# A change to a kernel

A Trainium2 kernel in raw Bass. Each change is traced through the code before it is run; then its result is given, and at the end why.

## The inputs

From the reference program:

~~~python
kernel_name = 'mk_adaln_d1_jaxref_r4_91c680'
~~~

The reference program's inputs, by name, type and shape:

~~~text
L0_attn_x: float32 [16, 512, 256]
L0_attn_Wq: float32 [512, 256]
L0_attn_Wkv_down: float32 [64, 256]
L0_attn_Wk_up: float32 [512, 64]
L0_attn_Wv_up: float32 [512, 64]
L0_attn_Wo: float32 [256, 512]
L0_ffn_Wr: float32 [256, 8]
L0_ffn_br: float32 [8]
L0_ffn_W1: float32 [8, 256, 1024]
L0_ffn_b1: float32 [8, 1024]
L0_ffn_W2: float32 [8, 1024, 256]
L0_ffn_b2: float32 [8, 256]
L0_ffn_gamma: float32 [256]
L0_ffn_beta: float32 [256]
L0_ffn_token_mask: int32 [4, 512]
L0_c: float32 [16, 256]
L0_wmod: float32 [256, 1536]
~~~

## The kernel

This version passes the check below. Parts that the changes do not touch are left out, as marked.

~~~python
import math
# ... lines 2 to 8 stand in the diff
NB, T, D = 16, 512, 256
H, R = 8, 64
KC = D // P
TC = T // P
NT = NB * T
NCH = NT // P
E, F = 8, 1024
CAP = -(-NT * 5 // (E * 4))
BLK = 256
SPARES = BLK
EPS = 1e-5
# ... lines 20 to 26 stand in the diff
class Stream:
    def __init__(self, sem, per, step, base):
        self.sem, self.per, self.step, self.base = sem, per, step, base
    def done(self, ins):
        ins.then_inc(self.sem, self.step)
    def wait(self, eng, b, k):
        value = b * (self.per * self.step) + (k + 1) * self.step + self.base
        if not isinstance(value, int) or value > self.base:
            eng.wait_ge(self.sem, value)
def start(eng, streams):
    for stream in streams:
        if stream.base:
            eng.sem_inc(stream.sem, stream.base)
# ... lines 40 to 43 left out
        self.sem, self.parity = sem, parity
    def done(self, ins):
        ins.then_inc(self.sem, 16)
    def wait(self, eng, b):
        eng.wait_ge(self.sem, b * 8 + (16 - 8 * self.parity))
class Chain:
    def __init__(self, eng, sem):
        self.eng, self.sem, self.n = eng, sem, 0
# ... lines 52 to 59 left out
def build_program(nc, ap, out):
    top = ExitStack()
    with top:
        def sb(name, shape, dt=F32, ctx=top):
            return ctx.enter_context(nc.sbuf_tensor(name, shape, dt))
        def sem(name, ctx=top):
            return ctx.enter_context(nc.semaphore(name))
        PS = top.enter_context(nc.psum_tensor("PS", [P, 8, 512], F32))
        h2_dram = nc.dram_tensor("h2_rows", [NT + SPARES, D + E], F32).ap()
        acc_dram = nc.dram_tensor("acc_rows", [NT + SPARES, D], F32).ap()
        mod_dram = nc.dram_tensor("mod_rows", [NB, 5, D], F32).ap()
        m = dict(PS=PS, h2_dram=h2_dram, acc_dram=acc_dram, mod_dram=mod_dram)
        m["X1"] = sb("X1", [P, NCH, D])
        m["IDENT"] = sb("IDENT", [P, P])
        m["LOGITS"] = sb("LOGITS", [P, NCH, E])
        m["SAME"], m["LOWER"] = sb("SAME", [P, P]), sb("LOWER", [P, P])
        for k, shape in (("RANK8", [P, E]), ("IOT", [P, P]), ("SPARE", [P, E * CAP // P]), ("TOK1", [P, 2, NCH]), ("ECOL", [P, 1]),
                         ("PIDX", [P, 1]), ("LOW8", [P, 1]), ("NEED", [P, BASE - 1]), ("NBLEV", [P, NBLV]),
                         ("LEVEL", [P, NDIG, BASE]), ("STEP", [P, NDIG, BASE]), ("MOVE", [P, NDIG, BASE])):
            m[k] = sb(k, shape)
        with ExitStack() as attn:
            def sba(name, shape, dt=F32):
                return sb(name, shape, dt, attn)
            for k, shape, dt in (
# ... lines 84 to 88 left out
                    ("SA", [P, KC, NB], F32), ("CA1", [P, KC, NB], F32),
                    ("K2", [P, 2, T], F32R), ("Q2", [P, H, T], F32R),
# ... lines 91 to 94 left out
        m["GBG"], m["s_gbg"] = sb("GBG", [P, NB, D]), sem("tgbg")
        m["INFO"], m["GATEp"] = sb("INFO", [1, 3 * E + 2], I32), sb("GATEp", [P, 7])
        m["s_w1"], m["s_w2"], m["s_b"] = Stream(sem("fw1"), 1, 16, 0), Stream(sem("fw2"), 1, 16, 0), sem("fb")
        with nc.Block() as block:
            with ExitStack() as kept:
                def sbk(name, shape, dt=F32):
                    return sb(name, shape, dt, kept)
                m["IDX"] = sbk("IDX", [P, E * CAP // P], U32)
# ... lines 103 to 111 left out
def attention(nc, ap, m, sem, sb):
    PS, IDENT, X1, LOGITS = m["PS"], m["IDENT"], m["X1"], m["LOGITS"]
    AH, AL, DH, DL, GH, GL, WR, BR = (m[k] for k in ("AH", "AL", "DH", "DL", "GH", "GL", "WR", "BR"))
    x_rows = ap["L0_attn_x"].rearrange("b (c p) n -> p (b c) n", p=P)
    NHI, NLO = sb("NHI", [P, KC, T], F32R), sb("NLO", [P, KC, T], F32R)
    MODB = sb("MODB", [P, 4, D])
    K1, K2 = sb("K1", [P, 2, T], F32R), m["K2"]
    V1, ONE = m["V1"], m["ONE"]
    Q1, Q2 = sb("Q1", [P, H, T], F32R), m["Q2"]
    NMAX, MROW = sb("NMAX", [P, 2, 2 * TC]), sb("MROW", [2 * TC, P], F32R)
    PF, SF = sb("PF", [P, 2 * TC, T]), sb("SF", [P, 2, 2, T])
    SPAN = (NB - 4) * TC * D
    def late(offset, *shape, rows=P):
        size = math.prod(shape)
        assert offset + size <= SPAN
        flat = X1[0:rows, 4 * TC:NCH, :].rearrange("p c n -> p (c n)")[:, offset:offset + size]
        if len(shape) == 2:
            return flat.rearrange("p (j n) -> p j n", j=shape[0])
        return flat
    WQ, WK, WD = late(0, H, D, rows=R), late(2048, H, R, rows=R), late(2560, D, rows=R)
    C, SG, ST = late(2816, D, rows=NB), late(3072, D, rows=NB), late(3328, KC, NB)
    DIFF, DIFM = late(3360, P).bitcast(I32), late(3488, P).bitcast(I32)
# ... lines 134 to 140 stand in the diff
    modt_ps = PS[:, 1, 0:4 * NB].rearrange("p (j b) -> p j b", j=4)
    wdt_ps = PS[:, 2, 0:KC * R].rearrange("p (k r) -> p k r", k=KC)
    def pair_ps(j):
        return PS[:, 3 * (j // 2), (j % 2) * D:(j % 2 + 1) * D]
    s_c, s_wmt, s_wa, s_wm, s_wo, s_gb, s_wr = (sem(x) for x in ("s_c", "s_wmt", "s_wa", "s_wm", "s_wo", "s_gb", "s_wr"))
    s_id, s_zero, s_const, s_keypad, s_pad, s_diff, s_mask = (sem(x) for x in ("s_id", "s_zero", "s_const", "s_keypad", "s_pad", "s_diff", "s_mask"))
# ... lines 147 to 151 left out
    XF, RDEN = sb("XF", [P, T]), sb("RDEN", [P, T // 32])
    XH, XL = sb("XH", [P, H // 2, T], F32R), sb("XL", [P, H // 2, T], F32R)
    XN1, H2 = sb("XN1", [P, TC, D]), sb("H2", [P, TC, D])
    LTF = sb("LTF", [P, T])
    YT = sb("YT", [P, 2, D])
    NF, H2T = sb("NF", [P, KC, T]), sb("H2T", [P, TC, KC, P])
# ... lines 158 to 162 left out
    def S(name, per, step=1, base=1):
        streams.append(Stream(sem(name), per, step, base))
# ... lines 165 to 180 left out
    s_mdma, m["s_h2out"] = S("mdma", H // 2, 16), S("h2out", 2, 16)
    s_h2out = m["s_h2out"]
    def st_bank(n):
        return PS[:, n % 2, :]
    def mx_bank(n):
        return PS[:, 2 + n % 2, :]
    def num_bank(p):
        return PS[:, 4 + p % 2, :]
# ... lines 189 to 218 left out
    def exists(b):
        return not isinstance(b, int) or 0 <= b < NB
    def job_bank(job):
        return PS[:, 6 + banks[job], :]
    def final(b):
        return isinstance(b, int) and b == NB - 1
    final_den, FINAL_PROJ = mx_bank(0), (0, 1, 3, 4)
    s_hmul2, s_hadd2 = sem("hmul2"), sem("hadd2")
    def proj_bank(b, job):
        return PS[:, FINAL_PROJ[job[1]], :] if final(b) else job_bank(job)
# ... lines 229 to 242 left out
    def batches(eng, body, first=3, looped=NB - 6):
# ... lines 244 to 249 left out
        for b in range(first + looped, NB + 2):
            body(b, b % 2)
    with nc.Block() as block:
        @block.sync
        def _(sp):
            def load_x(b, par, row):
                sp.dma_start(X1[:, bass.ds(row, TC), :], x_rows[:, bass.ds(row, TC), :]
                             ).then_inc(s_xin[par].sem, 16)
# ... lines 258 to 268 left out
            for j, name in enumerate(("L0_ffn_gamma", "L0_ffn_beta")):
                sp.dma_start(GB[:, j, :], ap[name].partition_broadcast(NB)).then_inc(s_gb, 16)
# ... lines 271 to 273 left out
            for row in range(NT, NT + SPARES, P):
                sp.dma_start(m["h2_dram"][row:row + P, :], ZERO).then_inc(s_out, 16)
                sp.dma_start(m["acc_dram"][row:row + P, :], ZERO[:, 0:D]).then_inc(s_out, 16)
            def body(b, par):
                if not (isinstance(b, int) and b == -2) and exists(b + 3):
                    row = snap(sp, (b + 3) * TC)
                    s_stat[0].wait(sp, b + 1, 2 * TC - 1)
                    load_x(b + 3, 1 - par, row)
                for n in range(UNITS):
# ... lines 283 to 297 left out
                    for _, pb in due((MOD_AT,), b, n):
                        row = snap(sp, pb)
                        s_gbb.wait(sp, pb - 1, TC - 1)
                        sp.dma_start(MODB[:, :, :], m["mod_dram"][bass.ds(row, 1), 0:4, :].rearrange("a j n -> (a j) n").partition_broadcast(P)
                                     ).then_inc(s_modin[(par - MOD_AT // UNITS) % 2].sem, 16)
            batches(sp, body)
        @block.gpsimd
        def _(pool):
            pool.memset(IDENT[:, :], 0.0).then_inc(s_id, 1)
            pool.wait_ge(s_id, 1)
            pool.affine_select(out=IDENT[:, :], in_=IDENT[:, :], compare_op=ALU.not_equal, fill=1.0, base=0,
                               pattern=[[-1, P]], channel_multiplier=1).then_inc(s_id, 1)
# ... lines 310 to 314 left out
            pool.iota(DIFF, pattern=[[1, P]], base=P, channel_multiplier=-1).then_inc(s_diff, 1)
# ... lines 316 to 318 left out
            def norm_scale(b):
# ... lines 320 to 322 left out
                cols, k, st = slice(0 if new else TC, 2 * TC if old else TC), scale_of(b), s_norm
                mean, var = MV[:, cols, 0], MV[:, cols, 1]
                v, y, t, nmr = (x[:, cols] for x in (NV, NY, NTMP, NB1))
                eps, half, one5, neg1 = (x[:, cols] for x in (EPSC, HALF, ONE5, NEG1))
# ... lines 327 to 363 left out
            def routing_constants():
                n = [0]
                def link(ins):
                    ins.then_inc(s_rc, 1)
                    n[0] += 1
                    pool.wait_ge(s_rc, n[0])
                f32 = dict(allow_small_or_imprecise_dtypes=True)
                RANK8, IOT, SPARE, TOK1, NEED, NBLEV = (m[x] for x in ("RANK8", "IOT", "SPARE", "TOK1", "NEED", "NBLEV"))
                LEVEL, STEP, MOVE = (m[x] for x in ("LEVEL", "STEP", "MOVE"))
                link(pool.iota(RANK8[:, :], pattern=[[-1, E]], base=E, channel_multiplier=0, **f32))
                link(pool.iota(ECOLI, pattern=[[0, 1]], base=0, channel_multiplier=1))
                link(pool.iota(m["PIDX"][:, :], pattern=[[0, 1]], base=0, channel_multiplier=1, **f32))
# ... lines 376 to 388 stand in the diff
                link(pool.tensor_tensor(COUNT, COUNT, SIGN, ALU.mult))
                link(pool.memset(MID2[:, :, 0:BY_DVE + 1], 0.0))
                for half in range(2):
                    link(pool.memset(MID2[:, half, BY_DVE + 1:], 0.5 * weight(NDIG // 2 * (half + 1) - 1)))
                link(pool.memset(NEED[:, 0:BY_DVE], float(CAP)))
                link(pool.memset(NEED[:, BY_DVE:], float(2 * CAP - NT)))
                for j, blocks in enumerate((0, 0, 2, 3, 4)):
                    link(pool.memset(NBLEV[:, j:j + 1], float(2 * blocks * BLK - NT)))
                for d in range(NDIG):
                    link(pool.tensor_scalar(STEP[:, d, :], SIGN, weight(d), None, ALU.mult))
                    link(pool.tensor_scalar(LEVEL[:, d, :], COUNT, weight(d), None, ALU.mult))
                for half in range(2):
                    rows = slice(NDIG // 2 * half, NDIG // 2 * (half + 1))
                    link(pool.tensor_tensor(LEVEL[:, rows, :], LEVEL[:, rows, :],
                                            MID2[:, half:half + 1, :].broadcast_to([P, NDIG // 2, BASE]), ALU.add))
# ... lines 404 to 407 left out
            def body(b, par):
                for n in range(UNITS):
# ... lines 410 to 420 left out
                    for job in [x for x in ORDER if x[0] == "n1t" and (at_slot(x) + LAG["n1t"]) % UNITS == n]:
                        idx, jb = job[1], b + job[2]
                        if exists(jb):
                            s_nhi.wait(pool, jb, idx)
                            s_q.wait(pool, jb - 1, 3)
                            s_nlo.done(pool.tensor_tensor(NLO[:, idx, :], NF[:, idx, :], NHI[:, idx, :].bitcast(F32),
                                                          ALU.subtract))
                    if n % 8 == (XH_AT + 1) % 8:
                        xb, p = unit(b, n - XH_AT - 1)
                        p = p // 8
                        if exists(xb) and not (final(xb) and p == H // 2 - 1):
                            s_xhi.wait(pool, xb, p)
                            s_proj.wait(pool, xb - 1, TC - 1)
                            s_xlo.done(pool.tensor_tensor(XL[:, p, :], XF[:, :], XH[:, p, :].bitcast(F32), ALU.subtract))
# ... lines 435 to 448 left out
            s_xn2.wait(pool, NB - 1, TC - 1)
            for c in range(TC):
                add_beta(NB - 1, c)
        @block.scalar
        def _(act):
# ... lines 454 to 456 left out
            for j in range(2):
                act.activation(DH[:, :, j * R:(j + 1) * R], wdt_ps, ACT.Copy).then_inc(s_aset, 1)
            act.activation(C[:, 0:1], C[:, 1:2], ACT.Exp)
            def body(b, par):
                for n in range(UNITS):
                    at = (b, n) if isinstance(b, int) else None
                    if at == (-1, 8):
                        act.wait_ge(s_pset, A_DONE)
                        for k in range(KC):
                            act.activation(AH[:, k, :], PS[:, 4 + k, :], ACT.Copy, scale=float(R) ** -0.5).then_inc(s_aset, 1)
                        act.wait_ge(s_dset, SA_DONE)
                    if at == (-1, 12):
                        act.wait_ge(s_pset, WOT_T)
                        for j in range(2):
                            act.activation(WOT[:, 2 * j:2 * j + 2, :], PS[:, 3 * j, :].rearrange("p (j n) -> p j n", j=2),
                                           ACT.Copy).then_inc(s_aset, 1)
                    if at == (-1, 13):
                        act.wait_ge(s_pset, G_DONE)
                        for j in range(2):
                            act.activation(GH[:, 2 * j:2 * j + 2, :], PS[:, 3 * j, :].rearrange("p (j n) -> p j n", j=2),
                                           ACT.Copy).then_inc(s_aset, 1)
                    if at == (-1, 26):
                        act.wait_ge(s_pset, MODS)
                        for j, raw in ((0, PS[0:NB, 1, 0:D]), (2, PS[0:NB, 1, D:2 * D]), (1, PS[0:NB, 0, 0:D]), (4, PS[0:NB, 0, D:2 * D])):
                            act.activation(MR[:, j, :], raw, ACT.Copy).then_inc(s_aset, 1)
# ... lines 482 to 486 left out
                    for job, odds in [(job, odds) for job in ORDER for odds, lag in ACTS.get(job[0], ()) if (at_slot(job) + lag) % UNITS == n]:
# ... lines 488 to 493 left out
                        jp = (par + off) % 2
                        if kind == "mrow":
                            s_mt.wait(act, jb, idx)
                            s_mdma.wait(act, jb, idx - 1)
                            s_mrow.done(act.activation(MROW[:, :], bank[0:2 * TC, 0:P], ACT.Copy))
                        elif kind == "q":
                            s_q.wait(act, jb, idx)
                            s_st.wait(act, jb - 1, 8 * idx + 7)
                            for odd in odds:
                                for half in range(2):
                                    s_qhi.done(act.activation(Q1[half * R:(half + 1) * R, 2 * idx + odd, :],
                                                              bank[odd * R:(odd + 1) * R, :], ACT.Copy))
                        elif kind == "lat":
                            s_lat.wait(act, jb, 0)
                            s_st.wait(act, jb - 2, UNITS - 1)
                            s_latc.done(act.activation(K1[0:R, jp, :], bank[0:R, :], ACT.Copy))
                            s_vt.wait(act, jb - 1, 0)
                            s_latc.done(act.activation(LTF[:, :], bank, ACT.Copy))
                            s_latc.wait(act, jb, 0)
                            s_latc.done(act.activation(K2[0:R, jp, :], K1[0:R, jp, :].bitcast(F32), ACT.Copy))
                        elif kind == "vt":
                            s_vt.wait(act, jb, 0)
                            s_pv.wait(act, jb - 2, TC * (H // 2) - 1)
                            s_v.done(act.activation(V1[:, jp, :, :],
                                                      bank.rearrange("p (c r) -> p c r", c=TC)[:, :, 0:R], ACT.Copy))
                        elif kind == "n1t":
                            s_n1t.wait(act, jb, idx)
                            s_nlo.wait(act, jb - 1, idx)
                            s_nf.done(act.activation(NF[:, idx, :], bank, ACT.Identity,
                                                     bias=m["SA"][:, idx, bass.ds(jb, 1)], scale=m["CA1"][:, idx, bass.ds(jb, 1)]))
# ... lines 524 to 541 left out
                    for c, pb in due(XN2_AT, b, n):
                        s_norm.wait(act, scale_of(pb + 1), NORM_OPS - 1)
                        s_h2out.wait(act, pb - 1, 1)
# ... lines 545 to 556 left out
        def _(dve):
# ... lines 558 to 642 left out
            def body(b, par):
                pb, pp, nb = b - 1, 1 - par, b + 2
                for n in range(UNITS):
# ... lines 646 to 719 left out
                    for c, nb in due([x - 2 * UNITS for x in STAT_AT], b, n) if at is None or b != -1 else [(c, 1) for c in range(TC) if n == 13]:
                        if c == 0:
                            s_xin[par].wait(dve, nb)
# ... lines 723 to 725 left out
        def _(pe):
# ... lines 727 to 770 left out
            def body(b, par):
                for n in range(UNITS):
# ... lines 773 to 800 left out
                    if exists(tb):
                        (p, odd, c), kp = split(u), (par + (n + 1) // UNITS) % 2
# ... lines 803 to 808 left out
                        keys = slice(c * P, (c + 1) * P)
# ... lines 810 to 812 left out
                    if exists(tb):
                        h, c, kp = u // TC, u % TC, (par + (n + AHEAD) // UNITS) % 2
# ... lines 815 to 819 left out
                    for job in JOBS.get(n, []):
# ... lines 821 to 826 left out
                        jp = (par + off) % 2
# ... lines 828 to 830 left out
                        elif kind == "q":
                            s_nhi.wait(pe, jb, KC - 1)
                            s_nlo.wait(pe, jb, KC - 1)
                            cols = slice(2 * idx * R, 2 * (idx + 1) * R)
                            for k in range(KC):
                                last = hi_lo_matmul(pe, bank, (AH[:, k, cols], AL[:, k, cols]),
# ... lines 837 to 877 left out
                    if n % 4 == PV_AT % 4:
                        tb, u = unit(b, n - PV_AT)
                        if exists(tb):
                            p, vp = u // 8, (par + (n - PV_AT) // UNITS) % 2
# ... lines 882 to 912 left out
def route(nc, ap, m, sem, sb, block):
    PS, IDENT, LOGITS = m["PS"], m["IDENT"], m["LOGITS"]
    NS = NCH // TC
    SLOTC = E * CAP // P
    RING = 8
    STEPS = 2 * NCH // RING
    FAR = 4.0 * NT
    EQ, OH1, OH2, L2 = (sb(x, [P, NCH, E]) for x in ("EQ", "OH1", "OH2", "L2"))
    KEY = sb("KEY", [P, TC, NS, E])
    M1, M2, I1, I2, EX, W1, W2, DEN = (sb(x, [P, NCH]) for x in ("M1", "M2", "I1", "I2", "EX", "W1", "W2", "DENr"))
    HI, LO, LOW, SGN, EQT, RANK, SEL, SCAN, DST, ZT = (
        sb(x, [P, T]) for x in ("HI", "LO", "LOW", "SGN", "EQT", "RANK", "SEL", "SCAN", "DST", "ZT"))
    SAME, LOWER, ONES, BEFORE = m["SAME"], m["LOWER"], sb("ONES", [P, P]), sb("BEFORE", [P, P])
    RANK8, IOT, SPARE, TOK1, ECOL, PIDX, LOW8 = (m[x] for x in ("RANK8", "IOT", "SPARE", "TOK1", "ECOL", "PIDX", "LOW8"))
    LEVEL, STEP, MOVE, NEED, NBLEV = (m[x] for x in ("LEVEL", "STEP", "MOVE", "NEED", "NBLEV"))
    CAND, CNTS, NEXTC = sb("CAND", [P, 2, BASE]), sb("CNTS", [P, BASE - 1]), sb("NEXTC", [P, BASE])
    PASS, DIG = sb("PASS", [P, BASE - 1]), sb("DIG", [P, 1])
# ... lines 930 to 971 stand in the diff
        pool.tensor_scalar(PICK[:, :], IOT[:, 0:E], PRIOR[:, 0:1], OVER[:, 0:1], ALU.is_equal, ALU.mult).then_inc(s_nbp, 1)
        pool.tensor_scalar(LASTB[:, :], BLOCKS[:, :], -1.0, None, ALU.add).then_inc(s_nbp, 1)
        pool.wait_ge(s_nbp, 3)
        for j, which in enumerate((PIDX, LASTB, FIRSTB)):
            pool.tensor_scalar(TABLE[:, j * E:(j + 1) * E], PICK[:, :], which[:, :], None, ALU.mult).then_inc(s_nbp, 1)
            pool.wait_ge(s_nbp, 4 + j)
        pool.tensor_scalar(TABLE[:, 3 * E:3 * E + 1], OVER[:, 0:1], 1.0, None, ALU.mult).then_inc(s_nbp, 1)
# ... lines 979 to 992 stand in the diff
        act.wait_ge(s_pool, POOL_CONSTS)
        act.activation(SGN[:, :], HI[:, :], ACT.Sign, bias=ONES[:, 0:1], accum_out=ASG[:, :]).then_inc(s_asg, 1)
        def blocks(d):
            if d == 1:
                act.wait_ge(s_nbt, 1)
                act.activation(TOTAL[:, :], asg_ps, ACT.Copy).then_inc(s_nba, 1)
            if d == 2:
                act.wait_ge(s_nbt, 2)
                act.activation(PRIOR[:, :], prior_ps, ACT.Copy, accum_out=FIRSTB[:, :]).then_inc(s_nba, 1)
                act.activation(JUNKB[:, :], OVER[:, :], ACT.Copy, accum_out=BLOCKS[:, :]).then_inc(s_nba, 1)
        for d in range(NDIG):
            if d % (NDIG // 2) == 0:
                act.wait_ge(s_split, 3 if d else 1)
            act.wait_ge(s_db, d + 1)
            for j in range(BY_DVE + 1, BASE):
                act.activation(JUNK[j - 1][:, :], (LOW if d >= NDIG // 2 else HI)[:, :], ACT.Sign, bias=CAND[:, d % 2, j:j + 1],
                               accum_out=CNTS[:, j - 1:j]).then_inc(s_cnta, 1)
# ... lines 1010 to 1022 stand in the diff
        sp.dma_start(m["B1R"][:, :], ap["L0_ffn_b1"].rearrange("e (f p) -> (e f) p", p=P)).then_inc(m["s_b"], 16)
        sp.dma_start(m["B2"][:, :, :], ap["L0_ffn_b2"].partition_broadcast(P)).then_inc(m["s_b"], 16)
        sp.dma_start(m["GBG"][:, :, :], m["mod_dram"][:, 4, :].partition_broadcast(P)).then_inc(m["s_gbg"], 16)
        sp.wait_ge(s_key, TC)
        rows = m["h2_dram"][0:NT, D:D + E].rearrange("(c q p) e -> q p c e", p=P, q=TC)
        for q in range(TC):
            sp.dma_start(rows[q], KEY[:, q, :, :]).then_inc(s_tab, 16)
        sp.wait_ge(s_info, 1)
# ... lines 1031 to 1037 left out
    def _(pe):
# ... lines 1039 to 1044 left out
        for d in range(NDIG):
            pe.wait_ge(s_cnt, BY_DVE * (d + 1))
            pe.wait_ge(s_cnta, (BASE - 1 - BY_DVE) * (d + 1))
            pe.matmul(cnt_ps, SAME[:, :], CNTS[:, :], start=True, stop=True).then_inc(s_sum, 1)
            if d == 1:
                pe.wait_ge(s_pool, BEFORE_AT)
# ... lines 1051 to 1057 left out
        pe.wait_ge(s_tot, 1)
        pe.matmul(tot_ps, SAME[:, :], CNT[:, 3:4], start=True, stop=True)
        pe.matmul(off_ps, LOWER[:, :], CNT[:, 2:3], start=True, stop=True).then_inc(s_sum, 1)
        pe.wait_ge(s_tot, 2)
        pe.matmul(off_ps, LOWER[:, :], CNT[:, 5:6], start=True, stop=True).then_inc(s_sum, 1)
        pe.wait_ge(s_tot, 3)
# ... lines 1064 to 1079 stand in the diff
        def link(ins):
            ins.then_inc(s_dve, 1)
            n[0] += 1
            dve.wait_ge(s_dve, n[0])
        rank8 = RANK8[:, :].unsqueeze(1).broadcast_to([P, NCH, E])
        link(dve.tensor_reduce(M1[:, :], LOGITS[:, :, :], AX.X, ALU.max))
        link(dve.tensor_tensor(EQ[:, :, :], LOGITS[:, :, :], by_expert(M1[:, :]), ALU.is_equal))
        link(dve.tensor_tensor(EQ[:, :, :], EQ[:, :, :], rank8, ALU.mult))
        link(dve.tensor_reduce(I1[:, :], EQ[:, :, :], AX.X, ALU.max))
        link(dve.tensor_tensor(OH1[:, :, :], rank8, by_expert(I1[:, :]), ALU.is_equal))
        link(dve.scalar_tensor_tensor(out=L2[:, :, :], in0=OH1[:, :, :], scalar=-3.0e38, in1=LOGITS[:, :, :],
                                      op0=ALU.mult, op1=ALU.add))
        link(dve.tensor_reduce(M2[:, :], L2[:, :, :], AX.X, ALU.max))
        link(dve.tensor_tensor(DEN[:, :], M2[:, :], M1[:, :], ALU.subtract))
        dve.sem_inc(s_dd, 1)
        link(dve.tensor_tensor(EQ[:, :, :], L2[:, :, :], by_expert(M2[:, :]), ALU.is_equal))
        link(dve.tensor_tensor(EQ[:, :, :], EQ[:, :, :], rank8, ALU.mult))
        link(dve.tensor_reduce(I2[:, :], EQ[:, :, :], AX.X, ALU.max))
        link(dve.tensor_tensor(OH2[:, :, :], rank8, by_expert(I2[:, :]), ALU.is_equal))
# ... lines 1099 to 1106 left out
        dve.wait_ge(s_pool, POOL_CONSTS)
# ... lines 1108 to 1111 left out
        m["s_h2out"].wait(dve, NB - 1, 1)
# ... lines 1113 to 1118 left out
        def digit(d):
            half, par, last = d // (NDIG // 2), d % 2, d % (NDIG // 2) == NDIG // 2 - 1
            dve.wait_ge(s_db, d + 1)
            for j in range(1, BY_DVE + 1):
                dve.tensor_scalar(JUNK[j - 1][:, :], (HI, LOW)[half][:, :], CAND[:, par, j:j + 1], None, ALU.is_ge, ALU.add,
                                  accum_out=CNTS[:, j - 1:j]).then_inc(s_cnt, 1)
            dve.tensor_tensor(NEXTC[:, :], CAND[:, par, :], MOVE[:, d, :], ALU.add).then_inc(s_ab, 1)
# ... lines 1126 to 1129 left out
            if d == 6:
                dve.wait_ge(s_nbt, 3)
                dve.tensor_copy(m["INFO"][:, :], table_ps[0:1, :]).then_inc(s_info, 1)
# ... lines 1133 to 1136 left out
            dve.scalar_tensor_tensor(out=CAND[:, 1 - par, :], in0=STEP[:, d, :], scalar=DIG[:, :], in1=NEXTC[:, :],
# ... lines 1138 to 1142 left out
        dve.scalar_tensor_tensor(out=LOW[:, :], in0=HI[:, :], scalar=CAND[:, NDIG // 2 % 2, 0:1], in1=LO[:, :], op0=ALU.subtract,
# ... lines 1144 to 1150 left out
        link(dve.tensor_scalar(EQT[:, :], LOW[:, :], thr, None, ALU.is_equal, ALU.add, accum_out=CNT[:, 2:3]))
# ... lines 1152 to 1155 left out
        link(dve.scalar_tensor_tensor(out=RANK[:, :], in0=SGN[:, :], scalar=FAR, in1=SCAN[:, :], op0=ALU.mult, op1=ALU.add))
        dve.wait_ge(s_sum, NDIG + 1)
        link(dve.tensor_scalar(CNT[:, 4:5], tot_ps, 0.5, float(CAP - NT // 2), ALU.mult, ALU.add))
        link(dve.tensor_tensor(CNT[:, 4:5], CNT[:, 4:5], off_ps, ALU.subtract))
# ... lines 1160 to 1164 left out
        link(dve.scalar_tensor_tensor(out=DST[:, :], in0=SCAN[:, :], scalar=CNT[:, 6:7], in1=SEL[:, :],
                                      op0=ALU.add, op1=ALU.mult))
# ... lines 1167 to 1169 left out
        def to_integers(j):
            link(dve.tensor_scalar(DI[:, j, :], D12[:, j, :], float(BIG), None, ALU.add))
# ... lines 1172 to 1174 left out
        def to_floats(j):
            dve.wait_ge(s_dv, 4 * j + 2)
            dve.tensor_copy(AF[:, j, :], AI[:, j, :]).then_inc(s_dv, 1)
            dve.tensor_copy(BF[:, j, :], BI[:, j, :]).then_inc(s_dv, 1)
            dve.wait_ge(s_dv, 4 * j + 4)
        def second(j):
            if j == 0:
                link(dve.tensor_tensor(EQ[:, :, :], by_tok, by_expert(D12[:, 0, :]), ALU.is_equal))
            elif j == 1:
                link(dve.scalar_tensor_tensor(out=EQ[:, :, :], in0=EQ[:, :, :], scalar=float(BIG), in1=by_tok,
# ... lines 1185 to 1189 left out
            elif j == 4:
                to_places(1)
            elif j == 5:
                to_floats(1)
        link(dve.tensor_reduce(D12[:, 0, :], by_tok, AX.X, ALU.min))
# ... lines 1195 to 1215 stand in the diff
        streams.append(Stream(sem(name), per, step, base))
        return streams[-1]
    FC, BT = F // P, BLK // P
    x = {}
    for k, per in (("w1h", 2), ("w2h", 1), ("w1l", 2), ("w2l", 1)):
# ... lines 1221 to 1223 left out
    x["gx"], x["sc"], x["tok"] = S("fgx", 1, 16 * BT, 0), S("fsc", BT, 16, 0), S("ftok", 4)
# ... lines 1225 to 1227 left out
    m["xs"], m["xstreams"], m["s_init"], m["s_idx"] = x, streams, sem("finit"), sem("fidx")
# ... lines 1229 to 1233 left out
def half_of_inner(j):
    return slice(j * (F // 2), (j + 1) * (F // 2))
def high_weights_1(act, m, a):
    m["s_w1"].wait(act, a, 0)
    for j in range(2):
        cols = half_of_inner(j)
        m["xs"]["w1h"].done(act.activation(m["W1H"][:, :, cols], m["W1F"][:, :, cols], ACT.Copy))
def high_weights_2(act, m, a):
    m["s_w2"].wait(act, a, 0)
    m["xs"]["w2h"].done(act.activation(m["W2H"][:, :, :], m["W2F"][:, :, :], ACT.Copy))
def low_weights_1(dve, m, a, j):
    cols = half_of_inner(j)
    m["xs"]["w1h"].wait(dve, a, j)
    m["xs"]["w1l"].done(dve.tensor_tensor(m["W1L"][:, :, cols], m["W1F"][:, :, cols], m["W1H"][:, :, cols].bitcast(F32), ALU.subtract))
# ... lines 1248 to 1252 left out
def first_scatter(pool, m):
    start(pool, m["xstreams"])
    s_init = m["s_init"]
    for k in ("TOKP", "TOKG", "TOKS", "TOKN"):
        pool.iota(m[k][:, :].bitcast(I32), pattern=[[P, BLK // P]], base=NT, channel_multiplier=1).then_inc(s_init, 1)
    pool.memset(m["YS"][:, :, :], 0.0).then_inc(s_init, 1)
    pool.memset(m["GATEp"][:, :], 0.0).then_inc(s_init, 1)
    pool.memset(m["NOUGHT"][:, :], 0).then_inc(s_init, 1)
    pool.wait_ge(s_init, 7)
    scatter(pool, m)
def experts(nc, ap, m, sem, sb, block):
    PS, IDENT, IDX, INFO = m["PS"], m["IDENT"], m["IDX"], m["INFO"]
# ... lines 1265 to 1278 left out
    s_w1h, s_w2h, s_w1l, s_w2l, s_gx, s_sc, s_tok = (m["xs"][x] for x in ("w1h", "w2h", "w1l", "w2l", "gx", "sc", "tok"))
# ... lines 1280 to 1282 left out
    xt_bank = PS[:, 0, :]
    xt = xt_bank.rearrange("p (k n) -> p k n", k=KC)
    def h_bank(f):
        return PS[:, 1 + f % 4, 0:BLK]
    def y_bank(t):
        return PS[:, 5 + t, 0:D]
# ... lines 1289 to 1313 left out
    def _(pool):
# ... lines 1315 to 1324 left out
        def block(e, a, g, k):
# ... lines 1326 to 1329 left out
            s_tok.done(pool.tensor_copy(TOKN[:, :], IDX[:, bass.ds(e * (CAP // P) + k * BT, BT)]))
# ... lines 1331 to 1340 left out
        m["s_h2out"].wait(pool, NB - 1, 1)
        def first(e, a, g):
            pool.wait_ge(m["s_idx"], 1)
        each(pool, first, block, block)
        total = pool.value_load(INFO[0:1, 3 * E + 1:3 * E + 2], min_val=2, max_val=E * MAXB)
        for late in range(2):
            g = total + late
# ... lines 1348 to 1355 left out
    def _(act):
# ... lines 1357 to 1363 left out
        act.activation(B1[:, :], xt_bank[:, 0:E * FC], ACT.Copy).then_inc(s_b1, 1)
# ... lines 1365 to 1422 left out
    def _(pe):
# ... lines 1424 to 1430 left out
        def mm1(g, f):
            s_gelu.wait(pe, g, f - 4)
            cols = slice(f * P, (f + 1) * P)
# ... lines 1434 to 1471 left out
def last_norm(nc, out, m, sem, sb, block):
    X1, PS, GBG, s_gbg = m["X1"], m["PS"], m["GBG"], m["s_gbg"]
    GROUPS = (2, 4, 4, 4, 2)
    FIRST = [sum(GROUPS[:j]) * TC for j in range(len(GROUPS) + 1)]
    STEPS, VAR_DONE, PAIRS, BANKS = 10, 6, NCH // 2, 8
    A = sb("A", [P, NCH, D])
    S6 = sb("S6", [P, NCH, 6])
    VAR, DEL, SUM, Y, TMP, NMR = (sb(x, [P, NCH]) for x in ("VAR", "DELt", "SUMt", "Yr", "TMP", "NMR"))
    GATE, HALF = sb("GATEt", [P, NB]), sb("HALFt", [P, NCH])
    s_half = sem("thalf")
    s_in, s_first = [sem(f"tin{b}") for b in range(NB)], [sem(f"tfirst{c}") for c in range(TC)]
# ... lines 1483 to 1490 left out
    def _(sp):
# ... lines 1492 to 1502 left out
        sp.wait_ge(s_out, 16 * NB)
    @block.vector
    def _(dve):
# ... lines 1506 to 1513 left out
        def step(j, k):
            cols = slice(FIRST[j], FIRST[j + 1])
# ... lines 1516 to 1520 left out
            elif k == 1:
                dve.tensor_tensor(d, mean_e, mean_o, ALU.subtract).then_inc(s_step, 1)
            elif k == 2:
                dve.wait_ge(s_step, STEPS * j + 1)
                dve.scalar_tensor_tensor(out=v, in0=m2_o, scalar=1.0 / D, in1=t, op0=ALU.mult, op1=ALU.add).then_inc(s_step, 1)
            elif k == 3:
                dve.wait_ge(s_step, STEPS * j + 3)
# ... lines 1528 to 1530 left out
            elif k == 5:
                dve.wait_ge(s_step, STEPS * j + 4)
# ... lines 1533 to 1536 left out
            elif k == 7:
                dve.wait_ge(s_step, STEPS * j + 7)
                dve.scalar_tensor_tensor(out=t, in0=t, scalar=-0.5, in1=v, op0=ALU.mult, op1=ALU.mult).then_inc(s_step, 1)
            elif k == 8:
                dve.wait_ge(s_step, STEPS * j + 8)
                dve.scalar_tensor_tensor(out=y, in0=t, scalar=1.5, in1=y, op0=ALU.add, op1=ALU.mult).then_inc(s_step, 1)
            elif k == 9:
                dve.wait_ge(s_step, STEPS * j + 9)
                dve.scalar_tensor_tensor(out=nmr, in0=s, scalar=-0.5, in1=y, op0=ALU.mult, op1=ALU.mult).then_inc(s_step, 1)
        def scale(q):
            dve.wait_ge(s_xn, 2 * q + 2)
            dve.tensor_tensor(A[:, 2 * q:2 * q + 2, :], pair_bank(q).rearrange("p (c n) -> p c n", c=2),
                              GBG[:, 2 * q // TC:2 * q // TC + 1, :].broadcast_to([P, 2, D]), ALU.mult).then_inc(s_mul, 1)
        dve.wait_ge(s_gbg, 16)
        for j in range(len(GROUPS) + 2):
# ... lines 1552 to 1555 left out
            early, late = slots * 3 // 8, slots - slots * 11 // 16
# ... lines 1557 to 1572 left out
    def _(act):
        for j in range(len(GROUPS)):
            act.wait_ge(s_step, STEPS * (j + 1))
            for c in range(FIRST[j], FIRST[j + 1]):
                if c % 2 == 0 and c // 2 >= BANKS:
                    act.wait_ge(s_mul, c // 2 - BANKS + 1)
                act.activation(pair_bank(c // 2)[:, c % 2 * D:(c % 2 + 1) * D], A[:, c, :], ACT.Identity,
                               scale=Y[:, c:c + 1], bias=NMR[:, c:c + 1]).then_inc(s_xn, 1)
    @block.gpsimd
    def _(pool):
        pool.memset(HALF[:, :], -0.5).then_inc(s_half, 1)
        pool.wait_ge(s_half, 1)
        def power(j):
            cols = slice(FIRST[j], FIRST[j + 1])
            pool.wait_ge(s_step, STEPS * j + VAR_DONE)
            pool.tensor_tensor(Y[:, cols], VAR[:, cols], HALF[:, cols], ALU.pow).then_inc(s_pow, 1)
# ... lines 1589 to 1609 left out
~~~

## The check

Each version is built for the chip and then run in the instruction-level simulator with its race detector on. The run must end, and the outputs must be finite and agree with the reference within bounds. A version can fail by a data race, a semaphore race, a deadlock, NaN or inf, wrong values, a read of memory that it has not written, or a refusal by the build. The simulator fills memory that was never written with NaN and refuses most reads of bytes that still belong to an earlier tile. The race detector takes semaphore waits and drains, with what follows from them, as order. Queue order serves between TensorE's matmuls and transposes, except in the row-tile case below; on another engine it does not order a compute instruction's write after an earlier compute instruction's read, whatever the distance. It also counts as data races, when nothing orders them, two engines on one PSUM bank and 32-partition quadrant, reads included; two matmuls from different row tiles of one tiling mode into one bank and quadrant; and two Pool instructions in which different Q7 cores both read or both write the same 16 partitions, the cores being counted from each operand's start partition. A wait on an engine's compute instruction covers its earlier compute instructions. Most reads of SBUF or PSUM bytes last written under another tensor's name are refused, padding included.

## Change 1, to the kernel above

~~~diff
--- before.py
+++ after.py
@@ -2,7 +2,7 @@
 from contextlib import ExitStack
 import concourse.bass as bass
 from concourse import mybir
-F32, F32R = mybir.dt.float32, mybir.dt.float32r
+F32, F32R, F16 = mybir.dt.float32, mybir.dt.float32r, mybir.dt.float16
 U32, I32 = mybir.dt.uint32, mybir.dt.int32
 ALU, ACT, AX = mybir.AluOpType, mybir.ActivationFunctionType, mybir.AxisListType
 P = 128
@@ -20,7 +20,7 @@
 UNITS = H * TC
 BIG = 127 * P
 NDIG, HALF_BITS, BASE, BY_DVE = 10, 15, 8, 4
-MID, AT_MID = NT // 2, 3.0 * NT / 4
+QUART = NT // 4
 NBLV = CAP // BLK
 def weight(d):
     return float(BASE ** (NDIG // 2 - 1 - d % (NDIG // 2)) << (HALF_BITS if d < NDIG // 2 else 0))
@@ -134,7 +134,7 @@
     WM, WO, WV = late(3616, KC, 6 * D), late(6688, KC, H * R), late(7712, H // 2, R)
     WOT, GB, MR = late(8224, H // 2, D), late(9248, 2, D, rows=NB), late(9760, 5, D, rows=NB)
     MA = late(11040, 2, D, rows=NB)
-    ZTOK, SIGN, COUNT, MID2 = late(11552, 2 * NCH), late(11680, BASE), late(11688, BASE), late(11696, 2, BASE)
+    SIGN, COUNT, MID2 = late(11680, BASE), late(11688, BASE), late(11696, 2, BASE)
     ECOLI = late(11712, 1).bitcast(I32)
     ZERO = MODB[:, :, :].rearrange("p j n -> p (j n)")[:, 0:D + E]
     silu_ps = PS[:, 0, 0:KC * NB].rearrange("p (k b) -> p k b", k=KC)
@@ -376,13 +376,11 @@
                 link(pool.tensor_scalar(m["LOW8"][:, :], m["PIDX"][:, :], float(E), None, ALU.is_lt))
                 link(pool.iota(IOT[:, :], pattern=[[1, P]], base=0, channel_multiplier=0, **f32))
                 link(pool.iota(SPARE[:, :].rearrange("p (k t) -> p k t", t=SPARES // P), pattern=[[0, E * CAP // SPARES], [P, SPARES // P]],
-                               base=NT + 1 - MID, channel_multiplier=1, **f32))
+                               base=NT, channel_multiplier=1, **f32))
                 for j in range(2):
-                    link(pool.iota(TOK1[:, j, :].rearrange("p (a b) -> p a b", a=TC), pattern=[[P, TC], [TC * P, NCH // TC]], base=1 - MID,
-                                   channel_multiplier=1, **f32))
-                tok = TOK1[:, :, :].rearrange("p j n -> p (j n)")
-                link(pool.tensor_scalar(ZTOK, tok, 0.0, AT_MID, ALU.is_equal, ALU.mult))
-                link(pool.tensor_tensor(tok, tok, ZTOK, ALU.add))
+                    for k in range(4):
+                        link(pool.iota(TOK1[:, j, :].rearrange("p (a k b) -> p k a b", a=TC, k=4)[:, k, :, :], pattern=[[P, TC], [TC * P, NB // 4]],
+                                       base=1 if k % 2 else -QUART, channel_multiplier=1, **f32))
                 link(pool.memset(SIGN[:, 0:BY_DVE + 1], 1.0))
                 link(pool.memset(SIGN[:, BY_DVE + 1:], -1.0))
                 link(pool.iota(COUNT, pattern=[[1, BASE]], base=0, channel_multiplier=0, **f32))
@@ -930,42 +928,48 @@
     CNT, SUMS = sb("CNT", [P, 8]), sb("SUMS", [P, 2])
     D12 = sb("D12", [P, 2, NCH])
     DI, AI, BI = (sb(x, [P, 2, NCH], U32) for x in ("DI", "AI", "BI"))
-    AF, BF = sb("AF", [P, 2, NCH]), sb("BF", [P, 2, NCH])
+    AF, BF = sb("AF", [P, 2, NCH], F16), sb("BF", [P, 2, NCH], F16)
     with ExitStack() as digits:
         BITS = digits.enter_context(nc.sbuf_tensor("BITS", [P, 2, T], U32))
         JUNK = [digits.enter_context(nc.sbuf_tensor(f"JUNK{j}", [P, T], F32)) for j in range(BASE - 1)]
-    OB, OE, OA = sb("OB", [P, 2, RING, P], F32R), sb("OE", [P, 2, RING, SLOTC]), sb("OA", [P, 2, RING, SLOTC], F32R)
-    RPOOL = 5
-    ZP = sb("ZP", [P, P])
-    LF, LM = sb("LF", [P, SLOTC]), sb("LM", [P, SLOTC])
+    OB, OE, OA = (sb(x, [P, 2, w, RING], F16) for x, w in (("OB", P), ("OE", SLOTC), ("OA", SLOTC)))
+    NUMB, TOK16 = sb("NUMB", [P, P, RING], F16), sb("TOK16", [P, 2 * NCH], F16)
+    sb("SPACE", [P, 3 * T + 192])
+    ZP = sb("ZP", [P, P], F16)
+    LW, LP, LBASE = sb("LW", [P, 2, SLOTC]), sb("LP", [P, 2, SLOTC]), sb("LBASE", [P, 2, SLOTC])
     ASG, TOTAL, OVER, PRIOR, FIRSTB, BLOCKS, LASTB = (
         sb(x, [P, w]) for x, w in (("ASG", 1), ("TOTAL", 1), ("OVER", NBLV), ("PRIOR", NBLV), ("FIRSTB", 1), ("BLOCKS", 1), ("LASTB", 1)))
     JUNKB, PICK, TABLE = sb("JUNKB", [P, NBLV]), sb("PICK", [P, E]), sb("TABLE", [P, 3 * E + 2])
     s_pool, s_dve, s_exp, s_key, s_tab = (sem(x) for x in ("s_rpool", "s_rdve", "s_rexp", "s_rkey", "s_rtab"))
     s_kt, s_sum, s_cnt, s_tot, s_dt = (sem(x) for x in ("s_rkt", "s_rsum", "s_rcnt", "s_rtot", "s_rdt"))
-    s_ob, s_oa, s_oe, s_oact, s_mm, s_list, s_dd = (sem(x) for x in ("s_rob", "s_roa", "s_roe", "s_roact", "s_rmm", "s_rlist", "s_rdd"))
+    s_ob, s_oa, s_oe, s_mm, s_list = (sem(x) for x in ("s_rob", "s_roa", "s_roe", "s_rmm", "s_rlist"))
+    s_dd = sem("s_rdd")
     s_cnta, s_split, s_db, s_ab, s_info, s_sgn = (sem(x) for x in ("s_rcnta", "s_rsplit", "s_rdb", "s_rab", "s_rinfo", "s_rsgn"))
     s_asg, s_nbp, s_nba, s_nbt, s_iot, s_dv = (sem(x) for x in ("s_rasg", "s_rnbp", "s_rnba", "s_rnbt", "s_riot", "s_rdv"))
-    ZEROS, BEFORE_AT, POOL_CONSTS = 3, 5, 5
+    ZEROS, BEFORE_AT, POOL_CONSTS = 3, 5, 7
     m["s_tab"] = s_tab
     kt_ps = PS[:, 0, :]
     cnt_ps, off_ps, tot_ps = PS[:, 1, 0:BASE - 1], PS[:, 2, 0:1], PS[:, 3, 0:1]
     dt_ps = PS[:, 4, :]
-    list_ps, iot_ps = PS[:, 5, 0:SLOTC], PS[:, 7, 0:P]
+    lists = PS[:, 5:8:2, 0:SLOTC]
+    list_ps = [PS[:, 5 + 2 * h, 0:SLOTC] for h in range(2)]
     asg_ps, prior_ps, table_ps = PS[:, 6, 0:1], PS[:, 6, 8:8 + NBLV], PS[:, 6, 16:16 + 3 * E + 2]
-    af, bf, tok = (x[:, :, :].rearrange("p j n -> p (j n)") for x in (AF, BF, TOK1))
+    af, bf = (x[:, :, :].rearrange("p j n -> p (j n)") for x in (AF, BF))
     def by_expert(x):
         return x.unsqueeze(2).broadcast_to([P, NCH, E])
     @block.gpsimd
     def _(pool):
         pool.memset(ONES[:, :], 1.0).then_inc(s_pool, 1)
         pool.memset(ZT[:, :], 0.0).then_inc(s_pool, 1)
+        m["s_h2out"].wait(pool, NB - 1, 1)
         pool.memset(ZP[:, :], 0.0).then_inc(s_pool, 1)
         pool.wait_ge(s_pool, ZEROS)
         pool.memset(BEFORE[:, :], 1.0).then_inc(s_pool, 1)
         pool.wait_ge(s_pool, ZEROS + 1)
         pool.affine_select(out=BEFORE[:, :], in_=BEFORE[:, :], compare_op=ALU.is_gt, fill=0.0, base=0,
                            pattern=[[1, P]], channel_multiplier=-1).then_inc(s_pool, 1)
+        for h in range(2):
+            pool.tensor_scalar(LBASE[:, h, :], SPARE[:, :], -1.0, float(QUART * (1 + 2 * h)), ALU.mult, ALU.add).then_inc(s_pool, 1)
         pool.wait_ge(s_nba, 1)
         pool.tensor_scalar(OVER[:, :], NBLEV[:, :], TOTAL[:, :], LOW8[:, :], ALU.is_lt, ALU.mult).then_inc(s_nbp, 1)
         pool.wait_ge(s_nba, 3)
@@ -979,14 +983,9 @@
         pool.wait_ge(s_nbp, 7)
         pool.tensor_scalar(TABLE[:, 3 * E + 1:3 * E + 2], BLOCKS[:, :], 1.0, None, ALU.mult).then_inc(s_nbp, 1)
         first_scatter(pool, m)
-        for j in range(STEPS):
-            pool.wait_ge(s_oe, j + 1)
-            pool.tensor_tensor(OA[:, j % 2, 0:RPOOL, :], OE[:, j % 2, 0:RPOOL, :],
-                               tok[:, j * RING:j * RING + RPOOL].unsqueeze(2).broadcast_to([P, RPOOL, SLOTC]),
-                               ALU.mult).then_inc(s_oa, 1)
+        pool.wait_ge(s_info, 1)
     @block.scalar
     def _(act):
-        act.activation(iot_ps, IOT[:, :], ACT.Copy).then_inc(s_iot, 1)
         act.wait_ge(s_dd, 1)
         act.activation(EX[:, :], DEN[:, :], ACT.Exp).then_inc(s_exp, 1)
         act.wait_ge(s_split, 1)
@@ -1010,13 +1009,12 @@
             blocks(d)
         act.wait_ge(s_ab, 2 * NDIG + 2)
         act.activation(SGN[:, :], LOW[:, :], ACT.Sign, bias=CAND[:, NDIG % 2, 0:1], scale=-1.0, accum_out=CNT[:, 1:2]).then_inc(s_sgn, 1)
+        m["s_h2out"].wait(act, NB - 1, 1)
+        act.activation(NUMB[:, :, :], IOT[:, :].unsqueeze(2).broadcast_to([P, P, RING]), ACT.Copy).then_inc(s_iot, 1)
+        act.activation(TOK16[:, :], TOK1[:, :, :].rearrange("p j n -> p (j n)"), ACT.Copy).then_inc(s_iot, 1)
         high_weights_1(act, m, 0)
         high_weights_2(act, m, 0)
-        for j in range(STEPS):
-            act.wait_ge(s_oe, j + 1)
-            for r in range(RPOOL, RING):
-                act.activation(OA[:, j % 2, r, :], OE[:, j % 2, r, :], ACT.Copy,
-                               scale=tok[:, j * RING + r:j * RING + r + 1]).then_inc(s_oact, 1)
+        act.wait_ge(s_info, 1)
         m["s_h2out"].wait(act, NB - 1, 1)
     @block.sync
     def _(sp):
@@ -1064,16 +1062,17 @@
         for q in range(TC):
             last = pe.transpose(dt_ps[:, q * P:(q + 1) * P], DST[:, q * P:(q + 1) * P], IDENT[:, :])
         last.then_inc(s_dt, 1)
-        for par in range(2):
-            pe.matmul(list_ps, ZP[:, :], ZP[:, 0:SLOTC], start=(par == 0), stop=False).then_inc(s_mm, 1)
+        for h in range(2):
+            pe.matmul(list_ps[h], ZP[:, :], ZP[:, 0:SLOTC], start=True, stop=False).then_inc(s_mm, 1)
         for j in range(STEPS):
             pe.wait_ge(s_ob, j + 1)
             pe.wait_ge(s_oa, j + 1)
-            pe.wait_ge(s_oact, (RING - RPOOL) * (j + 1))
             for r in range(RING):
-                last = pe.matmul(list_ps, OB[:, j % 2, r, :], OA[:, j % 2, r, :], start=False, stop=False)
+                last = pe.matmul(list_ps[j % 2], OB[:, j % 2, :, r], OA[:, j % 2, :, r], start=False, stop=False)
             last.then_inc(s_mm, 1)
-        pe.matmul(list_ps, ZP[:, :], ZP[:, 0:SLOTC], start=False, stop=True).then_inc(s_list, 1)
+        for h in range(2):
+            last = pe.matmul(list_ps[h], ZP[:, :], ZP[:, 0:SLOTC], start=False, stop=True)
+        last.then_inc(s_list, 1)
     @block.vector
     def _(dve):
         n = [0]
@@ -1195,21 +1194,26 @@
         to_integers(0)
         to_places(0)
         to_floats(0)
-        dve.wait_ge(s_iot, 1)
+        dve.wait_ge(s_iot, 2)
         for j in range(STEPS):
+            cols = slice(j * RING, (j + 1) * RING)
             dve.wait_ge(s_mm, j + 1)
-            dve.tensor_tensor(OE[:, j % 2, :, :], iot_ps[:, 0:SLOTC].unsqueeze(1).broadcast_to([P, RING, SLOTC]),
-                              af[:, j * RING:(j + 1) * RING].unsqueeze(2).broadcast_to([P, RING, SLOTC]), ALU.is_equal).then_inc(s_oe, 1)
-            dve.tensor_tensor(OB[:, j % 2, :, :], iot_ps.unsqueeze(1).broadcast_to([P, RING, P]),
-                              bf[:, j * RING:(j + 1) * RING].unsqueeze(2).broadcast_to([P, RING, P]), ALU.is_equal).then_inc(s_ob, 1)
+            dve.tensor_tensor(OE[:, j % 2, :, :], NUMB[:, 0:SLOTC, :], af[:, cols].unsqueeze(1).broadcast_to([P, SLOTC, RING]),
+                              ALU.is_equal).then_inc(s_oe, 1)
+            dve.tensor_tensor(OB[:, j % 2, :, :], NUMB[:, :, :], bf[:, cols].unsqueeze(1).broadcast_to([P, P, RING]),
+                              ALU.is_equal).then_inc(s_ob, 1)
+            dve.wait_ge(s_oe, j + 1)
+            dve.tensor_tensor(OA[:, j % 2, :, :], OE[:, j % 2, :, :], TOK16[:, cols].unsqueeze(1).broadcast_to([P, SLOTC, RING]),
+                              ALU.mult).then_inc(s_oa, 1)
             second(j)
         low_weights_1(dve, m, 0, 0)
         dve.wait_ge(s_list, 1)
-        link(dve.scalar_tensor_tensor(out=LF[:, :], in0=list_ps, scalar=0.0, in1=SPARE[:, :], op0=ALU.is_equal, op1=ALU.mult))
-        link(dve.tensor_scalar(LM[:, :], list_ps, AT_MID, -AT_MID, ALU.is_equal, ALU.mult))
-        link(dve.tensor_tensor(LF[:, :], LF[:, :], LM[:, :], ALU.add))
-        dve.scalar_tensor_tensor(out=m["IDX"][:, :], in0=list_ps, scalar=float(MID - 1), in1=LF[:, :], op0=ALU.add,
-                                 op1=ALU.add).then_inc(m["s_idx"], 1)
+        dve.tensor_scalar(LW[:, :, :], lists, 0.0, None, ALU.is_gt)
+        link(dve.scalar_tensor_tensor(out=LP[:, :, :], in0=lists, scalar=0.0, in1=LBASE[:, :, :], op0=ALU.not_equal, op1=ALU.mult))
+        link(dve.tensor_tensor(LP[:, :, :], LP[:, :, :], LW[:, :, :], ALU.subtract))
+        link(dve.tensor_tensor(LP[:, :, :], lists, LP[:, :, :], ALU.add))
+        link(dve.tensor_tensor(LP[:, 0, :], LP[:, 0, :], LP[:, 1, :], ALU.add))
+        dve.tensor_tensor(m["IDX"][:, :], LP[:, 0, :], SPARE[:, :], ALU.add).then_inc(m["s_idx"], 1)
 def expert_tiles(m, sem, sb):
     streams = []
     def S(name, per, step=1, base=1):
~~~

### Trace

1. Diff in order.
 - F16 name added; MID and AT_MID become QUART = 8192/4 = 2048; ZTOK dropped.
 - SPARE iota base is now NT; TOK1 is filled by eight iotas.
 - AF and BF become fp16. OB, OE and OA become fp16 with shape [P,2,w,8]. New: NUMB, TOK16, SPACE, LW, LP, LBASE. ZP is fp16. s_oact goes; POOL_CONSTS is 7.
 - list_ps becomes banks 5 and 7; iot_ps in bank 7 goes.
 - Pool waits on s_h2out before ZP, writes LBASE, loses its OA loop and gains an s_info wait.
 - ACT writes NUMB and TOK16 (s_iot to 2) and loses its OA loop.
 - PE alternates between the lists. DVE makes OE, OB and OA, and decodes with new arithmetic.

2. Sizes: CAP = 1280, SLOTC = 80, NCH = 64, RING = 8, STEPS = 16.

3. TOK1. Column = 16a + 4k + b, and the token is 128a + 512(4k+b) + p = 2048k + w, with w = 128a + 512b + p in 0..2047. Pattern [[P,4],[512,4]] over the view [a,b] gives w. Base is -2048 for even k and 1 for odd k, so values are -2048..-1 or 1..2048. Do they survive fp16? Integers up to 2048 in magnitude are exact there, and zero never occurs, so it stays free to mean "empty".

4. Which list takes which k? Step j covers columns 8j..8j+7. Even j holds k = 0,1 and odd j holds k = 2,3 (step 0: columns 0-7; step 9: columns 72-79, that is 8-15 of the next 16; step 15: the last eight). `list_ps[j % 2]` matches h = k // 2.

5. Decode. With v in list h, even k gives token = 4096h + w = v + 2048(1+2h), and odd k gives v - 1 + 2048(1+2h). LBASE = QUART(1+2h) - SPARE. LP = (v≠0)·LBASE - (v>0) + v. The sum over h, plus SPARE, is the token when one v is nonzero, and SPARE when both are 0. Example: token 2048 has k=1, w=0, v=1, giving 1 + 2048 - 1 = 2048. Token 8191: v=2048, h=1, giving 2048 + 6144 - 1 = 8191. SPARE starts at 8192, equal to the old 8193-4096+4095. These are all exact in fp32.

6. AF and BF in fp16. The places are derived from D12 + BIG, and BIG = 127·128 gives 127 and 0 if split by 128. The splitting lines are left out. Numbers of that kind are exact; NUMB holds 0..127. OE compares only 0..79, so 127 selects nothing.

7. Ring at j=0: the zero matmuls bring s_mm to 1 and then 2. DVE waits 1, writes OE[0] and OB[0], waits s_oe 1, writes OA[0] and increments s_oa. PE waits s_ob 1 and s_oa 1, then s_mm reaches 3. j=1 waits 2. j=2 waits 3, which is step 0's matmuls. Does anything cover DVE's own read of OE[0] before the overwrite at j=2? That read carries s_oa, PE waited on it before its matmuls, and s_mm 3 follows: ordered. j=15 waits 16, step 13's increment (2+14). PE never needs a later step than DVE has issued, so no cycle.

8. PSUM. Each list's first matmul has start=True over all 80 columns of its own bank, so bits in 5 and 7 are independent and later matmuls accumulate. The bits live per bank and quadrant, as the Trainium skill states for PSUM, so alternating groups in different banks cannot clear each other. s_list is on the last closing matmul; matmuls complete in program order. DVE reads both banks only after that. Bank 6 still carries asg, prior and table. Expert banks shown are 0, 1-4, 5 and 6; use of bank 7 in unprinted expert lines cannot be judged.

9. Operands. fp16 weights and moving data with step 8 and fp32 PSUM are legal. `lists` is one PSUM input per DVE instruction; the other is LBASE or LP in SBUF. Pool touches only SBUF (ZP, SPARE, LBASE). The `5:8:2` slice is an ordinary dim-1 step of two banks and leaves dim 0 alone. No accumulator output is fp16.

10. Space. Old AF+BF 1024 B, rings 8192+5120+5120 = 18432, ZP+LF+LM 1152: total 20608. New: 512; rings 4096+2560+2560 = 9216, NUMB 2048, TOK16 256, SPACE 6912, together 18432; ZP 256 + LW/LP/LBASE 1920 = 2176: total 21120. Growth is 512 B per partition; the overall total cannot be formed.

11. BITS (4096) and JUNK (7×2048) fill exactly that 18432. Thus ZP and LBASE, written early, lie beyond them. NUMB at 9216..11263 and TOK16 up to 11519 lie on JUNK2 and JUNK3, which DVE writes (j=1..4). Does ACT overwrite them too soon? It first waits `s_ab, 2 * NDIG + 2`, and its SGN needs the final CAND, which depends on PE's sum after the last s_cnt. Those JUNK writes are done. OE and OA lie on JUNK0..2, also DVE's, with waits between. OB lies on BITS exactly as before.

12. Attention tiles underneath: the printed h2out waits precede ZP, LBASE and NUMB. ASG moves up by 512 B, but its writer waits s_pool 7, which follows Pool's h2out wait. BITS moves down 512 B; its writing lines are not printed.

13. s_pool counts: ONES 1, ZT 2, ZP 3, BEFORE 4, select 5, LBASE 6 and 7. PE's BEFORE_AT of 5 still covers ZP and BEFORE. DVE's POOL_CONSTS wait at 7 covers LBASE. Pool reaches 7 before its s_nba wait, so ACT's wait cannot close a cycle.

14. NUMB and TOK16 each increment s_iot; DVE waits 2. ACT's write needs only earlier DVE results and h2out, and DVE reaches the wait later.

15. Waits removed: Pool and ACT on s_oe 16. These also ordered DVE's INFO write before `value_load(INFO...)`; the added `wait_ge(s_info, 1)` does so directly. IDX is read after `pool.wait_ge(m["s_idx"], 1)`. Could ACT's expert tiles land on tiles DVE still reads? B1's source comes from bank 0, presumably from a PE transpose, and any PE work there queues behind matmuls that waited s_oa 16; the exact lines are left out.

16. Decode chain: LW has no increment, but the next DVE instruction's link wait covers it. Each LP step is linked, and the last writes IDX.

17. Weighing: no printed line yields a failure. The riskiest new access is ACT's NUMB write over DVE's JUNK2 and JUNK3, closed by `act.wait_ge(s_ab, 2 * NDIG + 2)`. What remains is the unprinted overlays of expert tiles. A pass is expected.

Verdict before the run: it passes the check (chance of passing: 79 in 100).

### Result

The version failed with a semaphore race.

~~~text
SemaphoreRace: DVE (I-11143) waits for semaphore $171 fw1h >= 2, which can be met by Pool (I-10490) (incremented it to 1), Activation (I-10582) (incremented it to 2) and also by Activation (I-10582) (incremented it to 2), Activation (I-10583) (incremented it to 3): on hardware the wait may pass after either.
~~~

## Trying a fix

The message concerns `low_weights_1(dve, m, 0, 0)`: `fw1h` has base 1, so its `m["xs"]["w1h"].wait(dve, a, j)` asks for 2. Pool (I-10490) adds the base in `start(pool, m["xstreams"])`. Activation (I-10582) and (I-10583) are the two halves in `high_weights_1`. Pool plus the first half gives 2, but so do both halves without Pool. Before the change, Pool's `s_oa` increments came after `first_scatter`; PE waited on them and DVE waited on `s_mm`, so the base was in before DVE's wait. Removing Pool's OA loop and giving `s_oa` to DVE cut that path. A repair must order Pool's base before both halves. A wait on `s_init` before ACT writes NUMB does this, and through `s_iot` and `s_oa` also restores the order for DVE and PE increments on the other streams.

~~~diff
--- before.py
+++ after.py
@@ -1011,4 +1011,5 @@
         act.activation(SGN[:, :], LOW[:, :], ACT.Sign, bias=CAND[:, NDIG % 2, 0:1], scale=-1.0, accum_out=CNT[:, 1:2]).then_inc(s_sgn, 1)
         m["s_h2out"].wait(act, NB - 1, 1)
+        act.wait_ge(m["s_init"], 7)
         act.activation(NUMB[:, :, :], IOT[:, :].unsqueeze(2).broadcast_to([P, P, RING]), ACT.Copy).then_inc(s_iot, 1)
         act.activation(TOK16[:, :], TOK1[:, :, :].rearrange("p j n -> p (j n)"), ACT.Copy).then_inc(s_iot, 1)
~~~

Pool reaches 7 on `s_init` only after `start`, so I-10582 follows the base and I-10583 follows both increments that DVE's wait counts. Pool's printed waits before that point need ACT only up to `s_nba` 3, given at digit 2, so no cycle appears. No space or stream count changes. The remaining risk is a second fault in unprinted expert tiles or waits that the removed `s_oe` waits used to order; it is moderate, and a pass is more likely. Chance of passing: 81 in 100.

The patched version passed the check.

The run confirms that the race is gone and that no second fault was hidden; the patched version was not run on a chip. The patch cures the fault, but the NUMB and TOK16 copies, and DVE's ring behind `s_iot`, now also wait for Pool's seven initial writes, an overlap given up. "A repair must order Pool's base before both halves" is too strong: before the change neither half was ordered after the base, and the version passed, because DVE's wait was ordered after the base and after both halves.

## Why change 1 failed

Different sets of increments must not be able to meet one wait; the rule comes from the message. An increment left out of the count is safe when it is ordered after the wait, or after the increments that the wait counted.

Before the change, Pool's `s_oa` came after `first_scatter` and reached DVE through PE's `s_mm`, with no order between Pool's base and ACT's halves. ACT's `s_oact` increments came after both halves and reached DVE through PE's `s_mm` too, so all three increments of `fw1h` were in before DVE's wait. The change cut both paths. The only wait that the change added between DVE and Pool, `pool.wait_ge(s_info, 1)`, points the wrong way. The wait before NUMB orders the base before both halves, so DVE's wait counts the base and the first half, and the second half is ordered after both.

On a chip this wait looks harmless: Pool supplies only 1, so reaching 2 needs at least the first ACT copy, the one DVE reads, and ScalarE's queue is strict FIFO. A late base only delays the wait. By the code, only the checker objects here.

The trace in hindsight. Step 15 went wrong. It listed the removed waits as "Pool and ACT on s_oe 16", leaving out PE's removed wait on `s_oact`, and followed only what those two engines had waited for. It did not follow the removed increment, Pool's `ALU.mult).then_inc(s_oa, 1)`, forward through `pe.wait_ge(s_oa, j + 1)` and `dve.wait_ge(s_mm, j + 1)`. Step 7 had already stated that DVE now increments `s_oa`, but checked only the ring's slots and cycles.

No step visited `low_weights_1(dve, m, 0, 0)` with its semaphore, though `Stream.wait`, `start` and `high_weights_1` are all printed. Step 13's `POOL_CONSTS` and the `s_nbt` path both end before `first_scatter`, so neither supplies the edge. Step 17 therefore put the remaining risk in unprinted overlays while this race stood in printed lines; the patched version passed with those overlays untouched.

The byte sums in steps 10 and 11 and the decode in step 5 recount correctly. Step 11's "OB lies on BITS exactly as before" is inexact: the old OB of 8192 B also covered JUNK0 and JUNK1, the new one of 4096 B covers BITS alone. That has no part in this failure.

To carry over. When work moves off an engine, follow its removed increments forward as well as its removed waits back, and check whether they were what ordered that engine's earlier increments, such as a semaphore's base, before another engine's wait on the same semaphore.
